# A change to a kernel

A Trainium2 kernel in raw Bass. Each change is traced through the code before it is run; then its result is given, and at the end why.

## The inputs

From the reference program:

~~~python
kernel_name = 'mk_conv_preact_d4_conv_nchw16_r2_c6fa05'
~~~

The reference program's inputs, by name, type and shape:

~~~text
x: float32 [8, 16, 112, 112]
L0_conv_w_qkv: float32 [48, 16]
L0_conv_w_proj: float32 [16, 16]
L0_conv_b_proj: float32 [16]
L0_conv_rel_pos_h: float32 [7, 1]
L0_conv_rel_pos_w: float32 [7, 1]
L1_conv_weight: float32 [16, 144]
L2_conv_W: float32 [4, 4, 48, 48, 3, 3]
L2_conv_b: float32 [4, 4, 48]
L3_conv_weight_int8: float32 [16, 16, 3, 3]
L3_conv_scale_weight: float32 [16]
L3_conv_bias: float32 [16]
~~~

## The kernel

This version passes the check below. Parts that the changes do not touch are left out, as marked.

~~~python
import numpy as np
import concourse.bass as bass
from concourse import mybir
from contextlib import ExitStack
FP32 = mybir.dt.float32
BF16 = mybir.dt.bfloat16
ALU = mybir.AluOpType
ACT = mybir.ActivationFunctionType
AX = mybir.AxisListType
B, CH, H, W = 8, 16, 112, 112
PW = 4
WPX = PW * PW
BLK = 7
BROWS = H // BLK
BP = BLK * CH
WROWS = BROWS // PW
CHUNK = PW * W
NWIN = W // PW
SUBS = 4
SW = NWIN // SUBS
G = H // 2
HG = G // 2
XP = W + 2
EPS = 1e-5
COLS, ROWS = 4, 4
PARTS = {("C", 0): (0, G // 4, G // 2, 3 * G // 4, G), ("I", 0): (0, G // 4, G // 2, 3 * G // 4, G), (3, 1): (0, G // 2, G)}
CONV_BANKS = 4
RIGHT, UP, DOWN = 0, 1, 2
def cell_outs(col, row):
    if col == COLS - 1:
        return [RIGHT] if row == ROWS - 1 else [DOWN]
    return {0: [RIGHT, DOWN], ROWS - 1: [RIGHT, UP]}.get(row, [RIGHT, UP, DOWN])
def cell_inputs(col, row):
    if col == 0:
        return [], [0]
    return [0, 1], ([2] if 0 < row < ROWS - 1 else [])
CELLS = [(c, r) for c in range(COLS) for r in range(ROWS)]
SLOTS = 4
def x_step(n_out):
    return {3: 2, 2: 2, 1: 4}[n_out]
def period(n_out):
    return {3: 4, 2: 2, 1: 4}[n_out]
def turns(n_out):
    return {3: 3, 2: 1, 1: 1}[n_out]
def strip_rows(n_out):
    return {3: 14, 2: 8, 1: 14}[n_out]
def slot_place(n_out, turn, slot):
    x, which = divmod(turn + slot, n_out)
    return turn + x, which
def passes(n_out, pair, single):
    xs = x_step(n_out)
    got = [("pair", x) for x in range(-1, xs + 1)] if pair else []
    return got + ([("single", x) for x in range(-1, xs + 1, 2)] if single else [])
def n_outs(n):
    return len(cell_outs(*CELLS[n])) if n >= 0 else 1
def w_width(n):
    return 32 * x_step(n_outs(n)) * n_outs(n)
def cell_passes(n):
    col, row = CELLS[n]
    return passes(len(cell_outs(col, row)), *cell_inputs(col, row))
W_SIZES = [len(cell_passes(n)) * w_width(n) for n in range(len(CELLS))]
W_FIRST = np.cumsum([0] + W_SIZES).tolist()
CONV1_PASSES = passes(1, [], [0])
def out_place(col, row, out):
    if out == RIGHT:
        return (row, 0)
    if out == UP:
        return (row - 1, 1)
    return (3, 1) if row == 2 and col > 0 else ("C", 0)
CONV1_CELL = 14
STRIPS = []
for _n in range(len(CELLS)):
    STRIPS += [(_n, g, q) for g in range(0, G, strip_rows(n_outs(_n))) for q in range(turns(n_outs(_n)))]
NS = len(STRIPS)
N1 = G // strip_rows(1)
LAST = len(CELLS) - 1
CELL_END = [1 + max(k for k, x in enumerate(STRIPS) if x[0] == n) for n in range(len(CELLS))]
CELL_START = [0] + CELL_END[:-1]
VEC_FIRST, VEC_LAST = 0, 3
VEC_START, VEC_END = CELL_START[VEC_FIRST], CELL_END[VEC_LAST]
NV = VEC_END - VEC_START
ADDED_BASE = 4
def bank_of(k):
    return (k - CELL_START[LAST] if k >= CELL_START[LAST] else k) % CONV_BANKS
def bank_before(k):
    earlier = [j for j in range(k) if bank_of(j) == bank_of(k)]
    return earlier[-1] if earlier else None
def strip_time():
    t, out = 0, []
    for s, g, q in STRIPS:
        if (s, g, q) == (CONV1_CELL, 0, 0):
            t += len(CONV1_PASSES) * G * W // 4
        out.append(t)
        t += len(cell_passes(s)) * strip_rows(n_outs(s)) * W // period(n_outs(s))
    return out, t
STRIP_T, IMAGE_T = strip_time()
NSUB = WROWS * SUBS
SUB0, SUB_DT = 0.183, 0.0318
def side_table(rows):
    rows = sorted(rows)
    table, k = [], 0
    for t in STRIP_T:
        upto = [r for r in rows if r[0] * IMAGE_T <= t]
        table.append(rows[k:len(upto)])
        k = len(upto)
    assert k == len(rows)
    return table
def _at(k):
    return STRIP_T[k] / IMAGE_T - 1e-6
def _between_groups(t):
    return min(_at(k) for k, x in enumerate(STRIPS) if x[2] == 0 and _at(k) >= t)
def _sub_t(j):
    return SUB0 + SUB_DT * j
PE_SIDE = side_table(
    [(_at(CELL_START[4] + 1), 0, "mean0", 0), (_at(CELL_START[4] + 2), 0, "var0", 0)]
    + [(_between_groups(_sub_t(SUBS * k) - 0.040), 1, "qkv", k) for k in range(WROWS)]
    + [(_between_groups(_sub_t(SUBS * k + SUBS - 1) + 0.075), 2, "proj", k) for k in range(WROWS)]
    + [(0.765, 3, "mean1", 0), (0.775, 3, "var1", 0)])
ACT_SIDE = side_table(
    [(_sub_t(SUBS * k) - 0.060, 0, "norm", k) for k in range(WROWS)]
    + [(_between_groups(_sub_t(SUBS * k) - 0.040) + 0.005, 1, "qkv", k) for k in range(WROWS)]
    + [(_sub_t(j) + 0.021, 2, "exp", j) for j in range(NSUB)])
def conv_block(nc, x, wqkv, wproj, bproj, rel_bias, w1, wc, bc, w3, sw3, b3, g_blk, g_pair, g_own, ident, out):
    ctx = ExitStack()
    with ctx:
        def sb(name, shape, dt=FP32):
            return ctx.enter_context(nc.sbuf_tensor(name, shape, dt))
        def sem(name):
            return ctx.enter_context(nc.semaphore(name))
        x1_dram = nc.dram_tensor("x1_scratch", [CH, H, W], FP32, kind="Internal").ap()
        x3_dram = nc.dram_tensor("x3_scratch", [B, 2 * CH, G * W], FP32, kind="Internal").ap()
        prm_dram = nc.dram_tensor("prm_scratch", [3, B * 2 * CH], FP32, kind="Internal").ap()
        P = [sb(f"pair{r}", [128, G, XP]) for r in range(ROWS)]
        C = sb("single", [128, G, XP])
        XR = sb("stream", [64, G, W])
        X2, X1 = XR[0:32], XR[32:64]
        w_conv = [sb(f"w_cells{k}", [128, max(W_SIZES)]) for k in range(2)]
        w_c1 = sb("w_conv1", [128, len(CONV1_PASSES) * 128])
        b_cell = sb("b_cells", [128, 3 * len(CELLS)])
        wq_sb = sb("w_qkv_sb", [BP, 3, BP])
        wp_sb = sb("w_proj_sb", [BP, BP])
        bp_sb = sb("b_proj_sb", [BP, 1])
        relb = sb("rel_bias_sb", [BP, WPX * WPX])
        gb = sb("g_blk_sb", [BP, BP])
        gp = sb("g_pair_sb", [BP, 64])
        go = sb("g_own_sb", [64, 64])
        zero_row = sb("zero_row", [CH, XP])
        minus_half = sb("minus_half", [128, B])
        X = sb("x_block", [BP, BROWS * W])
        QKV = sb("qkv", [BP, 2, 3, CHUNK])
        E = sb("scores", [BP, 2, SW, WPX * WPX])
        mx = sb("score_max", [BP, SW * WPX])
        den = sb("softmax_sum", [BP, SW * WPX])
        num = sb("weighted_sum", [BP, SW * WPX])
        att = sb("att", [BP, 2, CHUNK])
        st0 = sb("stats0", [BP, WROWS, 6])
        st2 = sb("stats2", [64, 4 * N1, 6])
        mv0 = sb("meanvar0", [BP, 2])
        mv1 = sb("meanvar1", [BP, 2])
        mv2 = sb("meanvar2", [64, 2])
        cur3 = sb("meanvar3", [32, 4])
        all3 = sb("meanvar3_all", [32, 4, B])
        nm0 = sb("norm0", [BP, 4])
        nm1 = sb("norm1", [64, 4])
        nm2 = sb("norm2", [64, 4])
        nm3 = sb("norm3", [32, 4, B])
        dev1 = sb("deviation1", [BP, 1])
        ext = sb("extremes", [32, 2, B])
        prmF = sb("prm_last", [128, 2, 2])
        scF = sb("scale_last", [128, 8])
        swF = sb("sw_last", [128, 2])
        conv_bank = [ctx.enter_context(nc.psum_tensor(f"conv_bank{k}", [128, 512], FP32))
                     for k in range(CONV_BANKS)]
        side_ps = ctx.enter_context(nc.psum_tensor("side_banks", [128, 3, 512], FP32))
        stat_ps = ctx.enter_context(nc.psum_tensor("stat_bank", [128, 512], FP32))
        relw = E[:, 0, 0, :]
        STAT = stat_ps[:, CHUNK:512]
        first_E = [E[:, 0], E[:, 1]] + [
            P[1][:].rearrange("p g x -> p (g x)")[0:BP, h * SW * WPX * WPX:(h + 1) * SW * WPX * WPX]
            .rearrange("p (w a) -> p w a", w=SW) for h in range(2)]
        eye = w_conv[1][0:BP, 0:BP]
        first_max = [mx, num]
        def row_max(m):
            return m[:].unsqueeze(2).to_broadcast([BP, SW * WPX, WPX])
        def first_sum(kind, j):
            return conv_bank[2 * (kind == "num") + j % 2][0:BP, 0:SW * WPX]
        flat = [t[:].rearrange("p g x -> p (g x)") for t in (*P, C)]
        XF = [flat[t][:, 0:G * W] for t in range(2)]
        VF = flat[2]
        Q = [flat[3].bitcast(BF16)[:, t * G * XP:(t + 1) * G * XP].rearrange("p (g x) -> p g x", g=G)
             for t in range(2)]
        QH = [flat[4].bitcast(BF16)[:, t * G * XP:(t + 1) * G * XP].rearrange("p (g x) -> p g x", g=G)
# ... lines 193 to 232 left out
        x3_stored = sem("x3_stored")
        halo = {(t, g): [sem(f"halo_{t}_{g}_{h}") for h in range(len(PARTS.get((t, g), (0, G))) - 1)]
                for t, g in [(r, g) for r in range(ROWS) for g in range(2)] + [("C", 0), ("I", 0)]}
        amax_ready = sem("amax_ready")
# ... lines 237 to 254 left out
        reads = {}
        for s in range(-1, len(CELLS)):
            if s <= 0:
                filled["in", s] = ("I", 0), n_batches["I", 0]
                n_batches["I", 0] += 1
                keys = [("I", 0)]
            else:
                pair, single = cell_inputs(*CELLS[s])
                keys = [(CELLS[s][1], g) for g in pair] + [("C", 0)] * len(single)
            reads[s] = [(k, n_batches[k] - 1) for k in keys]
            if 0 <= s < LAST:
                for o in cell_outs(*CELLS[s]):
                    key = out_place(*CELLS[s], o)
                    filled[s, o] = key, n_batches[key]
                    n_batches[key] += 1
        def part_rows(key, h):
            return PARTS.get(key, (0, G))[h:h + 2]
        def edges(key, h):
            lo, hi = part_rows(key, h)
            return [(0, 0)] * (lo == 0) + [(G - 1, 16)] * (hi == G)
        def halo_dmas(key, h):
            n = len(edges(key, h))
            return {"C": 5, "I": 5 + 2 * n, 0: 2 + n}.get(key[0], 2)
        def halo_value(i, key, batch, h):
            return (i * n_batches[key] + (batch + 1)) * halo_dmas(key, h) * 16
        def tensor_of(key):
            return {"C": C, "I": P[0]}.get(key[0]) or P[key[0]]
        def wait_relu(eng, i, k):
            eng.wait_ge(relu_done, i * NS + k + 1)
            if VEC_START <= k < VEC_END:
                if eng is nc.sync:
                    eng.sem_inc(sp_held, 1)
                eng.wait_ge(vec_relu_done, i * NV + k - VEC_START + 1)
        def wait_strip(eng, i, k):
            n, g, turn = STRIPS[k]
            eng.wait_ge(conv_done, i * NS + k - turn + turns(n_outs(n)))
            for key, batch in reads[n] if n < LAST and turn == 0 else []:
                if tensor_of(key) in [tensor_of(filled[n, o][0]) for o in cell_outs(*CELLS[n])]:
                    for h in range(1, len(halo[key])):
                        if g <= part_rows(key, h)[0] - 1 < g + strip_rows(n_outs(n)):
                            eng.wait_ge(halo[key][h], halo_value(i, key, batch, h))
        def slot_operands(k, slot):
            n, g, turn = STRIPS[k]
            outs, ng = cell_outs(*CELLS[n]), strip_rows(n_outs(n))
            x, which = slot_place(len(outs), turn, slot)
            at = slice(32 * slot, 32 * slot + 32)
            src = conv_bank[bank_of(k)][at, 0:ng * W // period(len(outs))].rearrange("p (g j) -> p g j", g=ng)
            if n == LAST:
                dst = src
            else:
                key = filled[n, outs[which]][0]
                dst = pixels(tensor_of(key), 32 * key[1], 32 * key[1] + 32, g, n, x)
            b = 3 * n + outs[which]
            return dst, src, b_cell[at, b:b + 1]
        def pixels(T, lo, hi, g, s, x):
            step = period(n_outs(s))
            return T[lo:hi, g:g + strip_rows(n_outs(s)), 1 + x:1 + x + W - step + 1:step]
        block = ctx.enter_context(nc.Block())
        @block.sync
        def _(sp):
            def load_x(i):
                sp.dma_start(X[:],
                             x[i].rearrange("c (k r) w -> k c (r w)", k=BLK)).then_inc(x_in, 16)
            def store_x1(i):
                sp.wait_ge(x1_ready, (i + 1) * WROWS)
                if not (isinstance(i, int) and i == 0):
                    sp.wait_ge(x1_in, i * 2 * 16)
                sp.dma_start(x1_dram.rearrange("c (k r) w -> k c (r w)", k=BLK),
                             X[:]).then_inc(x1_stored, 16)
            def fetch_x1(i):
                if not (isinstance(i, int) and i == 0):
                    sp.wait_ge(moved, i)
                    sp.sem_inc(sp_held, 1)
                sp.wait_ge(x1_stored, (i + 1) * 16)
                for r in range(2):
                    sp.dma_start(X1[r * CH:(r + 1) * CH],
                                 x1_dram.rearrange("c (g r) w -> c g r w", r=2)[:, :, r, :]
                                 ).then_inc(x1_in, 16)
            def send_halos(key, h):
                T = tensor_of(key)
                own = 32 * key[1]
                lo, hi = part_rows(key, h)
                top, bot = max(lo, 1), min(hi, G - 1)
                s = halo[key][h]
                if key[0] not in ("C", "I"):
                    at = 64 + own
                    sp.dma_start(T[at:at + 16, top:hi, :], T[own + 16:own + 32, top - 1:hi - 1, :]).then_inc(s, 16)
                    sp.dma_start(T[at + 16:at + 32, lo:bot, :], T[own:own + 16, lo + 1:bot + 1, :]).then_inc(s, 16)
                    for g, p in edges(key, h) if key[0] == 0 else []:
                        sp.dma_start(T[at + p:at + p + 16, g, :], zero_row[:]).then_inc(s, 16)
                    return
                sp.dma_start(T[32:48, top:hi, :], T[16:32, top - 1:hi - 1, :]).then_inc(s, 16)
                sp.dma_start(T[48:64, lo:bot, :], T[0:16, lo + 1:bot + 1, :]).then_inc(s, 16)
                sp.dma_start(T[64:96, lo:hi, 0:XP - 1], T[0:32, lo:hi, 1:XP]).then_inc(s, 16)
                sp.dma_start(T[96:112, top:hi, 0:XP - 1], T[16:32, top - 1:hi - 1, 1:XP]).then_inc(s, 16)
                sp.dma_start(T[112:128, lo:bot, 0:XP - 1], T[0:16, lo + 1:bot + 1, 1:XP]).then_inc(s, 16)
                for g, p in edges(key, h) if key[0] == "I" else []:
                    for at in (32 + p, 96 + p):
                        sp.dma_start(T[at:at + 16, g, :], zero_row[:]).then_inc(s, 16)
            def load_w(n):
                sp.dma_start(w_conv[n % 2][:, 0:W_SIZES[n]], wc[:, W_FIRST[n]:W_FIRST[n + 1]]).then_inc(w_in[n % 2], 16)
            def input_halos(i, s):
                for h in range(4):
                    sp.wait_ge(c_ready, i * 8 + 4 * (s + 1) + h + 1)
                    send_halos(("I", 0), h)
            def main(i, side, ahead):
                for n, (col, row) in enumerate(CELLS):
                    keys = [filled[n, o][0] for o in reversed(cell_outs(col, row))] if n < LAST else []
                    for end in range(G // 4, G + 1, G // 4):
                        parts = [(key, h) for key in keys for h in range(len(halo[key]))
                                 if part_rows(key, h)[1] == end]
                        if parts:
                            rows = min(end + 1, G)
                            strips = -(-rows // strip_rows(n_outs(n))) * turns(n_outs(n))
                            wait_relu(sp, i, CELL_START[n] + strips - 1)
                        for key, h in parts:
# ... lines 371 to 375 left out
                    if n == CONV1_CELL - 2 and side is not None:
                        input_halos(side, -1)
                        if ahead is not None:
                            load_x(ahead)
                    if n + 2 < len(CELLS) or side is not None:
                        sp.wait_ge(conv_done, i * NS + CELL_END[n])
                        load_w((n + 2) % len(CELLS))
                    if n == CONV1_CELL and side is not None:
                        input_halos(side, 0)
                sp.wait_ge(added, ADDED_BASE + (i + 1) * N1)
                sp.dma_start(x3_dram[i], X2.rearrange("p g w -> p (g w)")).then_inc(x3_stored, 16)
            load_x(0)
            for dst, src in ((gb[:], g_blk), (wq_sb[:], wqkv), (relb[:], rel_bias[0].partition_broadcast(BP)),
                             (relw, rel_bias[1].partition_broadcast(BP)), (wp_sb[:], wproj),
                             (bp_sb[:], bproj), (gp[:], g_pair), (go[:], g_own), (w_c1[:], w1), (b_cell[:], bc),
                             (swF[:, 0:1], sw3), (swF[:, 1:2], b3), (eye, ident)):
                sp.dma_start(dst, src).then_inc(consts_in, 16)
            store_x1(0)
            fetch_x1(0)
# ... lines 395 to 409 left out
            sp.wait_ge(amax_ready, 1)
            for k, src in enumerate((nm3[:, 2, :], nm3[:, 3, :], ext[:, 0, :])):
                sp.dma_start(prm_dram[k].rearrange("(p b) -> p b", p=32), src).then_inc(prm_out, 16)
            sp.wait_ge(prm_out, 48)
            sp.dma_start(amaxF, prm_dram[2].partition_broadcast(128)).then_inc(prm_in, 16)
# ... lines 415 to 419 left out
            for t in range(2):
                for h in range(2):
                    sp.wait_ge(q_ready, t * N1 + (HG // 14 + 1 if h == 0 else N1))
                    lo, hi = h * HG, (h + 1) * HG
                    top, bot = max(lo, 1), min(hi, G - 1)
                    for o in range(0, 128, 32):
                        sp.dma_start(QH[t][o:o + 16, top:hi, :], Q[t][o + 16:o + 32, top - 1:hi - 1, :]
                                     ).then_inc(q_halo[t][h], 16)
                        sp.dma_start(QH[t][o + 16:o + 32, lo:bot, :], Q[t][o:o + 16, lo + 1:bot + 1, :]
# ... lines 429 to 441 left out
        def _(pool):
            pool.memset(minus_half[:], -0.5).then_inc(half_set, 1)
            pool.wait_ge(half_set, 1)
            def clear(ap, counted, n):
                if n:
                    pool.wait_ge(counted, n)
                pool.memset(ap, 0.0).then_inc(counted, 1)
                return n + 1
            def rstd(i, k, nm, n):
                p = nm.shape[0]
                s = norm_sems[k]
                pool.wait_ge(s["base_ready"], i + 1)
                nc.gpsimd.tensor_tensor(nm[:, 2], nm[:, 1], minus_half[0:p, 0:n],
                                        ALU.pow).then_inc(s["rstd_done"], 1)
            rstd(0, 0, nm0[:].rearrange("p (k n) -> p k n", n=1), 1)
            n = 0
            for T in (P[0], P[2], P[3], C, P[1]):
                if T is P[1]:
                    for j in range(NSUB):
                        ea = first_E[j % 4].rearrange("p w (a b) -> p (w a) b", a=WPX)
                        pool.wait_ge(*((scores_ready, j) if j else (zeroed, n)))
                        pool.wait_ge(first_max_ready, j + 1)
                        nc.gpsimd.tensor_tensor(ea, ea, row_max(first_max[j % 2]), ALU.subtract).then_inc(scores_ready, 1)
                    pool.wait_ge(first_num_done, NSUB)
                n = clear(T[:, :, 0:XP:XP - 1], zeroed, n)
                for lo in ((64, 96) if T is not C else (32, 96)):
                    for g in (0, G - 1):
                        n = clear(T[lo:lo + 32, g, 1:XP - 1], zeroed, n)
            n = clear(zero_row[:], zeroed, n)
            pool.wait_ge(zeroed, n)
            rstd(0, 1, nm1[:].rearrange("p (k n) -> p k n", n=1), 1)
            rstd(0, 2, nm2[:].rearrange("p (k n) -> p k n", n=1), 1)
            with pool.Fori(0, B - 1) as b:
                rstd(b + 1, 0, nm0[:].rearrange("p (k n) -> p k n", n=1), 1)
                rstd(b + 1, 1, nm1[:].rearrange("p (k n) -> p k n", n=1), 1)
                rstd(b + 1, 2, nm2[:].rearrange("p (k n) -> p k n", n=1), 1)
            pool.wait_ge(conv_done, B * NS)
            n = 0
            for t in range(2):
                for T in (Q[t], QH[t]):
                    n = clear(T[:, :, 0:XP:XP - 1], q_zeroed, n)
                for g in (0, G - 1):
                    n = clear(QH[t][:, g, 1:XP - 1], q_zeroed, n)
            pool.wait_ge(q_zeroed, n)
            rstd(0, 3, nm3[:], B)
        @block.scalar
        def _(act):
            def side_step(i, kind, k):
# ... lines 490 to 495 left out
                elif kind == "qkv":
                    act.wait_ge(qkv_done, i * WROWS + k + 1)
                    act.wait_ge(att_ready, i * NSUB + SUBS * max(k - 1, 0))
                    nc.scalar.activation(QKV[:, k % 2], side_ps[0:BP, :, 0:CHUNK], ACT.Copy
                                         ).then_inc(qkv_ready, 1)
                else:
                    act.wait_ge(scores_ready, i * NSUB + k + 1)
                    e = first_E[k % 4] if isinstance(i, int) else E[:, k % 2]
                    nc.scalar.activation(e, e, ACT.Exp).then_inc(exp_done, 1)
            def conv_input(i, s, parts=(0, 1, 2, 3)):
                k, nm = (1, nm1) if s < 0 else (2, nm2)
                if 0 in parts:
                    act.wait_ge(norm_sems[k]["norm_ready"], i + 1)
                    if s < 0:
                        act.wait_ge(x1_in, (i + 1) * 32)
                edges = [0, *(q * G // 4 + 1 for q in (1, 2, 3)), G]
                for lo, hi in [(edges[q], edges[q + 1]) for q in parts]:
                    nc.scalar.activation(P[0][0:32, lo:hi, 1:W + 1], X1[:, lo:hi, :], ACT.Identity,
                                         bias=nm[32:64, 3:4], scale=nm[32:64, 2:3]).then_inc(c_ready, 1)
            def main(i, side):
                for k, (n, g, turn) in enumerate(STRIPS):
                    if side is not None:
                        for _, _, kind, j in ACT_SIDE[k]:
# ... lines 519 to 523 left out
                    wait_strip(act, i, k)
                    for slot in range(SLOTS // 2 if VEC_START <= k < VEC_END else SLOTS):
                        dst, src, bias = slot_operands(k, slot)
                        done = nc.scalar.activation(dst, src, ACT.Relu, bias=bias)
                    done.then_inc(relu_done, 1)
            act.wait_ge(consts_in, N_CONST * 16)
            side_step(0, "norm", 0)
# ... lines 531 to 550 left out
                                         ).then_inc(v_ready, 1)
            for s in range(28):
                act.wait_ge(conv3_done, s + 1)
                ps = conv_bank[s % CONV_BANKS][:, 0:4 * W]
                nc.scalar.activation(ps, ps, ACT.Identity, bias=swF[:, 1:2], scale=scF[:, 6:7]).then_inc(scaled, 1)
        @block.tensor
        def _(pe):
            def mean_step(i, k, mv, gmat, p, n=1):
                s = norm_sems[k]
                pe.wait_ge(s["meanvar_ready"], i + 1)
                nc.tensor.matmul(STAT[0:p, 0:n], gmat, mv[:, 0:n], start=True, stop=True).then_inc(s["mean_done"], 1)
            def var_step(i, k, mv, gmat, p, n=1):
                s = norm_sems[k]
                pe.wait_ge(s["spread_ready"], i + 1)
                nc.tensor.matmul(STAT[0:p, 0:2 * n], gmat, mv[:, 0:2 * n], start=True, stop=True
                                 ).then_inc(s["var_done"], 1)
            def side_step(i, kind, k):
                if kind == "mean0":
                    mean_step(i, 0, mv0, gb[:], BP)
                elif kind == "var0":
                    var_step(i, 0, mv0, gb[:], BP)
                elif kind == "mean1":
                    mean_step(i, 1, mv1, gb[:], BP)
                elif kind == "var1":
                    var_step(i, 1, mv1, gp[:], 64)
                elif kind == "qkv":
                    pe.wait_ge(xn_ready, i * WROWS + k + 1)
                    pe.wait_ge(qkv_ready, i * WROWS + k)
                    rhs = att[:, k % 2, :].rearrange("p (i w j) -> p w i j", i=PW, j=PW)
                    for o in range(3):
                        done = nc.tensor.matmul(side_ps[0:BP, o, 0:CHUNK], wq_sb[:, o, :], rhs, start=True, stop=True)
                    done.then_inc(qkv_done, 1)
                else:
                    pe.wait_ge(att_ready, i * NSUB + SUBS * (k + 1))
                    pe.wait_ge(x1_ready, i * WROWS + k)
                    rhs = att[:, k % 2, :].rearrange("p (w i j) -> p i w j", i=PW, j=PW)
                    nc.tensor.matmul(stat_ps[0:BP, 0:CHUNK], wp_sb[:], rhs, start=True, stop=True
                                     ).then_inc(proj_done, 1)
            def conv_strip(s, g, turn, ps, T_of, w):
                todo = CONV1_PASSES if s < 0 else cell_passes(s)
                for q, (kind, x) in enumerate(todo):
                    m = q * w_width(s) + 32 * turn
                    rhs = pixels(T_of(kind), 0, 128, g, s, turn + x)
                    done = nc.tensor.matmul(ps[:, 0:strip_rows(n_outs(s)) * W // period(n_outs(s))],
                                            w[:, m:m + 32 * SLOTS], rhs, start=q == 0, stop=q == len(todo) - 1)
                return done
            def wait_rows(i, s, g):
                ng = strip_rows(n_outs(s))
                for key, batch in reads[s]:
                    for h in range(len(halo[key])):
                        if g <= part_rows(key, h)[0] < g + ng:
                            pe.wait_ge(halo[key][h], halo_value(i, key, batch, h))
            def conv1(i):
                pe.wait_ge(qkv_ready, (i + 1) * WROWS)
                for n in range(N1):
                    wait_rows(i, -1, 14 * n)
                    if n >= 3:
                        pe.wait_ge(added1, i * N1 + n - 2)
                    conv_strip(-1, 14 * n, 0, side_ps[:, n % 3, :], lambda kind: P[0], w_c1).then_inc(conv1_done, 1)
            def norm2(i):
                mean_step(i, 2, mv2[32:64], go[32:64, :], 64)
                var_step(i, 2, mv2[32:64], go[32:64, :], 64)
            def main(i, side):
                for k, (s, g, turn) in enumerate(STRIPS):
                    if side is not None:
                        for _, _, kind, j in PE_SIDE[k]:
                            side_step(side, kind, j)
                        if k == CELL_START[CONV1_CELL]:
                            conv1(side)
                        if k == CELL_END[CONV1_CELL] - 1:
                            norm2(side)
                    if turn == 0:
                        wait_rows(i, s, g)
                    if k == CELL_START[s]:
                        pe.wait_ge(w_in[s % 2], (i * 8 + s // 2 + 1) * 16)
                    if k >= CONV_BANKS:
                        wait_relu(pe, i, bank_before(k))
                    else:
                        pe.wait_ge(added, ADDED_BASE + i * N1 - N1 + k + 1)
                    conv_strip(s, g, turn, conv_bank[bank_of(k)],
                               lambda kind: P[0] if s == 0 else C if kind == "single" else P[CELLS[s][1]],
                               w_conv[s % 2]).then_inc(conv_done, 1)
            pe.wait_ge(consts_in, N_CONST * 16)
            def first_sums(kind, j, done_sem):
                e = first_E[j % 4].rearrange("p w (a b) -> p (w a) b", b=WPX)
                for b in range(WPX):
                    done = nc.tensor.matmul(first_sum(kind, j), eye, e[:, :, b], start=b == 0, stop=b == WPX - 1)
                done.then_inc(done_sem, 1)
            side_step(0, "mean0", 0)
            side_step(0, "var0", 0)
            side_step(0, "qkv", 0)
            def first_den(j):
                pe.wait_ge(exp_done, j + 1)
                if j >= 2:
                    pe.wait_ge(att_ready, j - 1)
                first_sums("den", j, first_den_done)
# ... lines 647 to 673 left out
            for s in range(28):
# ... lines 675 to 679 left out
                for q in range(6):
                    T, dx = (Q, QH)[q // 3][t], q % 3
                    done = nc.tensor.matmul(conv_bank[s % CONV_BANKS][:, 0:4 * W], w3b[:, q * 128:(q + 1) * 128],
                                            T[:, g:g + 4, dx:dx + W], start=q == 0, stop=q == 5)
                done.then_inc(conv3_done, 1)
        @block.vector
        def _(dve):
            class Chain:
                def __init__(self, s, per_image):
                    self.s, self.per, self.n, self.i = s, per_image, 0, 0
                def start(self, i):
                    self.i, self.n = i, 0
                def inc(self, ins):
                    self.n += 1
                    return ins.then_inc(self.s, 1)
                def wait(self):
                    dve.wait_ge(self.s, self.i * self.per + self.n)
                def hold(self):
                    self.wait()
                    dve.sem_inc(held, 1)
                def end(self):
                    assert self.n == self.per, self.n
# ... lines 702 to 705 left out
            def norm(i, k, ch, mv, dev, nm, n=1, base=0):
# ... lines 707 to 712 left out
                ch.wait()
                nc.vector.tensor_tensor(mv[:, n:2 * n], mv[:, n:2 * n], dev, ALU.add).then_inc(s["spread_ready"], 1)
                dve.wait_ge(s["var_done"], i + 1)
                ch.inc(nc.vector.tensor_copy(nm[:, 0:n], STAT[0:po, 0:n]))
                nc.vector.tensor_scalar(nm[:, n:2 * n], STAT[0:po, n:2 * n], EPS, None, ALU.add
                                        ).then_inc(s["base_ready"], 1)
                dve.wait_ge(s["rstd_done"], i + 1)
# ... lines 720 to 722 left out
            def block_stats(k, mv, ch):
                for c in range(WROWS):
                    chunk_stats(ch, c)
                aggregate(k, mv, ch)
            def chunk_stats(ch, c):
                ch.inc(nc.vector.bn_stats(st0[:, c, :], X[:, c * CHUNK:(c + 1) * CHUNK]))
            def aggregate(k, mv, ch):
                ch.hold()
                nc.vector.bn_aggr(mv[:], st0[:].rearrange("p c k -> p (c k)")).then_inc(norm_sems[k]["meanvar_ready"], 1)
            def products(i, j, side, e):
                k, s = divmod(j, SUBS)
                if s == 0:
                    dve.wait_ge(qkv_ready, i * WROWS + k + 1)
                lo, hi = s * SW * WPX, (s + 1) * SW * WPX
                shape = [BP, SW, WPX, WPX]
                q = QKV[:, k % 2, 0, lo:hi].rearrange("p (w a) -> p w a", a=WPX).unsqueeze(3).to_broadcast(shape)
                key = QKV[:, k % 2, 1, lo:hi].rearrange("p (w a) -> p w a", a=WPX).unsqueeze(2).to_broadcast(shape)
                e4 = e.rearrange("p w (a b) -> p w a b", a=WPX)
                side.inc(nc.vector.tensor_tensor(e4, q, key, ALU.mult))
                side.wait()
                side.inc(nc.vector.tensor_tensor(e, e, relb[:].unsqueeze(1).to_broadcast([BP, SW, WPX * WPX]), ALU.add))
                side.wait()
            def scores(i, j):
                e = E[:, j % 2]
                ea = e.rearrange("p w (a b) -> p (w a) b", a=WPX)
                products(i, j, side, e)
                dve.wait_ge(scores_ready, i * NSUB + j)
                side.inc(nc.vector.tensor_reduce(mx[:], ea, AX.X, ALU.max))
                side.wait()
                nc.vector.tensor_tensor(ea, ea, row_max(mx), ALU.subtract).then_inc(scores_ready, 1)
            def weigh(i, j):
                k, s = divmod(j, SUBS)
                lo, hi = s * SW * WPX, (s + 1) * SW * WPX
                e = E[:, j % 2]
                ea = e.rearrange("p w (a b) -> p (w a) b", a=WPX)
                e4 = e.rearrange("p w (a b) -> p w a b", a=WPX)
                v = QKV[:, k % 2, 2, lo:hi].rearrange("p (w a) -> p w a", a=WPX).unsqueeze(2).to_broadcast([BP, SW, WPX, WPX])
                dve.wait_ge(att_ready, i * NSUB + j)
                dve.wait_ge(exp_done, i * NSUB + j + 1)
                side.inc(nc.vector.tensor_reduce(den[:], ea, AX.X, ALU.add))
                side.wait()
                side.inc(nc.vector.tensor_tensor(e4, e4, v, ALU.mult))
                side.inc(nc.vector.reciprocal(den[:], den[:]))
                side.wait()
                side.inc(nc.vector.tensor_reduce(num[:], ea, AX.X, ALU.add))
                if s == 0:
                    dve.wait_ge(proj_done, i * WROWS + max(k - 1, 0))
                side.wait()
                nc.vector.tensor_tensor(att[:, k % 2, lo:hi], num[:], den[:], ALU.mult).then_inc(att_ready, 1)
            def residual(i, k):
                dve.wait_ge(proj_done, i * WROWS + k + 1)
                xc = X[:, k * CHUNK:(k + 1) * CHUNK]
                nc.vector.scalar_tensor_tensor(xc, stat_ps[0:BP, 0:CHUNK], bp_sb[:, 0:1], xc, ALU.add, ALU.add
                                               ).then_inc(x1_ready, 1)
            def add_strip(ps, xv, g, done_sem):
                for xo in range(4):
                    src = ps[32 * xo:32 * xo + 32, 0:14 * W // 4].rearrange("p (g j) -> p g j", g=14)
                    done = nc.vector.tensor_tensor(xv[:, g:g + 14, xo:W:4], src, xv[:, g:g + 14, xo:W:4], ALU.add)
                done.then_inc(done_sem, 1)
            def stream_stats(ch, xv, st, n):
                rows = xv.rearrange("p g w -> p (g w)")
                size = 14 * W // 4
                for c in range(4):
                    lo = (4 * n + c) * size
                    ch.inc(nc.vector.bn_stats(st[:, 4 * n + c, :], rows[:, lo:lo + size]))
            def empty_banks(i, first, end):
                for k in range(first, end):
                    wait_strip(dve, i, k)
                    for slot in range(SLOTS // 2, SLOTS):
                        dst, src, bias = slot_operands(k, slot)
                        done = nc.vector.tensor_scalar(dst, src, bias, 0.0, ALU.add, ALU.max)
                    done.then_inc(vec_relu_done, 1)
            def first_scores(j):
                products(0, j, first, first_E[j % 4])
                if j >= 2:
                    dve.wait_ge(scores_ready, j - 1)
                nc.vector.tensor_reduce(first_max[j % 2][:], first_E[j % 4].rearrange("p w (a b) -> p (w a) b", a=WPX),
                                        AX.X, ALU.max).then_inc(first_max_ready, 1)
            def first_weigh(j):
                k, s = divmod(j, SUBS)
                lo, hi = s * SW * WPX, (s + 1) * SW * WPX
                e4 = first_E[j % 4].rearrange("p w (a b) -> p w a b", a=WPX)
                v = QKV[:, k % 2, 2, lo:hi].rearrange("p (w a) -> p w a", a=WPX).unsqueeze(2).to_broadcast([BP, SW, WPX, WPX])
                dve.wait_ge(first_den_done, j + 1)
                nc.vector.tensor_tensor(e4, e4, v, ALU.mult).then_inc(first_weighted, 1)
            def first_divide(j):
                k, s = divmod(j, SUBS)
                lo, hi = s * SW * WPX, (s + 1) * SW * WPX
                if j:
                    dve.wait_ge(att_ready, j)
                first.inc(nc.vector.reciprocal(den[:], first_sum("den", j)))
                if s == 0 and k > 1:
                    dve.wait_ge(proj_done, k - 1)
                dve.wait_ge(first_num_done, j + 1)
                first.wait()
                nc.vector.tensor_tensor(att[:, k % 2, lo:hi], first_sum("num", j), den[:], ALU.mult).then_inc(att_ready, 1)
            def first_attention():
                first.start(0)
                dve.wait_ge(x_in, 16)
                block_stats(0, mv0, first)
# ... lines 823 to 885 left out
            def move_stream(i):
                dve.wait_ge(x3_stored, (i + 1) * 16)
                nc.vector.tensor_copy(X2, X1).then_inc(moved, 1)
            def main(i, side_image, finished):
                if side_image is not None:
                    attention(side_image, i, finished)
                else:
                    empty_banks(i, VEC_START, VEC_END)
                    finish(finished)
                    move_stream(finished)
                dve.wait_ge(moved, i + 1)
                for n in range(N1):
                    k = CELL_START[LAST] + n
                    dve.wait_ge(relu_done, i * NS + k + 1)
                    add_strip(conv_bank[bank_of(k)], X2, 14 * n, added)
            dve.sem_inc(added, ADDED_BASE)
            dve.wait_ge(consts_in, N_CONST * 16)
            nc.vector.tensor_tensor(relb[:], relb[:], relw, ALU.add).then_inc(relb_ready, 1)
            dve.wait_ge(relb_ready, 1)
            first_attention()
# ... lines 906 to 922 left out
            for k in range(2):
                last.inc(nc.vector.tensor_tensor(ext[:, k, :], ext[:, k, :], shift3, ALU.add))
            last.wait()
            nc.vector.scalar_tensor_tensor(ext[:, 0, :], ext[:, 1, :], -1.0, ext[:, 0, :], ALU.mult, ALU.max
# ... lines 927 to 943 left out
            for t in range(2):
                for c in range(N1):
# ... lines 946 to 949 left out
                    nc.vector.tensor_scalar(Q[t][:, 14 * c:14 * (c + 1), 1:W + 1], v.rearrange("p (g w) -> p g w", w=W),
                                            ROUND, ROUND, ALU.add, ALU.subtract).then_inc(q_ready, 1)
            for s in range(28):
                t, g = s // 14, 4 * (s % 14)
                xc = XF[t][:, g * W:(g + 4) * W]
                dve.wait_ge(scaled, s + 1)
                nc.vector.tensor_tensor(xc, conv_bank[s % CONV_BANKS][:, 0:4 * W], xc, ALU.add).then_inc(summed, 1)
N_CONST = 13
N_ZERO = 5 * 5 + 1
N_QZERO = 8
ROUND = 1.5 * 2.0 ** 23
SIDE_CHAIN = 2 * (WROWS + 3) + NSUB * 7 + 4 * N1 + 3
MAIN_CHAIN = 4 * N1 + 4
def _stationary(w, outs, chans, xs, kind, xo):
    n_out = len(outs)
    lhs = np.zeros((128, 32 * xs * n_out), w.dtype)
    for blk in range(8):
        if kind == "pair":
            half, grp, s, sh = blk // 4, blk // 2 % 2, blk % 2, 0
        else:
            sh, half, s, grp = blk // 4, blk // 2 % 2, blk % 2, 0
        ri = (-1, 2)[s] if half else s
        xi = xo + sh
        ch = 16 * chans[grp]
        for xq in range(xs):
            kx = xi - xq + 1
            if not 0 <= kx < 3 or xi > xs:
                continue
            for q, o in enumerate(outs):
                for ro in range(2):
                    ky = ri - ro + 1
                    if 0 <= ky < 3:
                        m = 32 * (xq * n_out + q) + 16 * ro
                        lhs[16 * blk:16 * blk + 16, m:m + 16] = w[16 * o:16 * o + 16, ch:ch + 16, ky, kx].T
    return lhs
def _arrays(a):
    f = np.float32
    x = a["x"]
    wqkv = np.zeros((BP, 3, BP), f)
    wproj = np.zeros((BP, BP), f)
    for k in range(BLK):
        s = slice(k * CH, (k + 1) * CH)
        for o in range(3):
            wqkv[s, o, s] = a["L0_conv_w_qkv"][o * CH:(o + 1) * CH].T
        wproj[s, s] = a["L0_conv_w_proj"].T
    grid = np.stack(np.meshgrid(np.arange(PW), np.arange(PW), indexing="ij")).reshape(2, -1)
    idx = grid[:, :, None] - grid[:, None, :] + (PW - 1)
    rel = np.stack([a["L0_conv_rel_pos_h"][idx[0].ravel(), 0], a["L0_conv_rel_pos_w"][idx[1].ravel(), 0]])
    w1 = a["L1_conv_weight"].reshape(CH, CH, 3, 3)
    w1s = np.stack([_stationary(w1, [0], [0, 0], 4, kind, xo) for kind, xo in CONV1_PASSES], 1).reshape(128, -1)
    wc = []
    for n, (col, row) in enumerate(CELLS):
        outs = cell_outs(col, row)
        pair, single = cell_inputs(col, row)
        xs = x_step(len(outs))
        for kind, xo in cell_passes(n):
            chans = pair if kind == "pair" else single * 2
            wc.append(_stationary(a["L2_conv_W"][col, row], outs, chans, xs, kind, xo))
    bc = np.tile(a["L2_conv_b"].reshape(len(CELLS) * 3, CH).T, (2 * SLOTS, 1))
    w3 = np.zeros((128, 6, 128), f)
    w8 = a["L3_conv_weight_int8"]
    for q in range(6):
        half, kx = q // 3, q % 3
        for m in range(4):
            for s in range(2):
                ri = (-1, 2)[s] if half else s
                for ro in range(2):
                    if 0 <= ri - ro + 1 < 3:
                        w3[m * 32 + 16 * s:m * 32 + 16 * s + 16, q, m * 32 + 16 * ro:m * 32 + 16 * ro + 16] = (
                            w8[:, :, ri - ro + 1, kx].T)
    group = np.arange(CH) // 2
    same = (group[:, None] == group[None, :]).astype(f)
    g_blk = np.tile(same, (BLK, BLK)) / (2 * BLK)
    g_pair = np.tile(same, (BLK, 4)) / (2 * BLK)
    g_own = np.kron(np.ones((2, 1)), np.tile(same, (2, 4))) / 4
    return {
        "x": x, "wqkv": wqkv, "wproj": wproj, "bproj": np.tile(a["L0_conv_b_proj"], BLK)[:, None],
        "rel_bias": rel, "w1": w1s, "wc": np.concatenate(wc, 1), "bc": bc, "w3": w3.reshape(128, -1),
        "sw3": np.tile(a["L3_conv_scale_weight"], 8)[:, None], "b3": np.tile(a["L3_conv_bias"], 8)[:, None],
        "g_blk": g_blk.astype(f), "g_pair": g_pair.astype(f), "g_own": g_own.astype(f),
        "ident": np.eye(BP, dtype=f),
    }
def kernel(**inputs):
    import concourse.bacc as _bacc
    from concourse.bass_utils import run_bass_kernel_spmd as _run
    nc = _bacc.Bacc("TRN2", target_bir_lowering=False, num_devices=1)
    arrays = {f"in_{n}": np.ascontiguousarray(v) for n, v in
              _arrays({n: np.asarray(v) for n, v in inputs.items()}).items()}
    args = [nc.dram_tensor(n, v.shape, mybir.dt.from_np(v.dtype), kind="ExternalInput").ap()
            for n, v in arrays.items()]
    args.append(nc.dram_tensor("out_dram", (B, CH, H, W), FP32, kind="ExternalOutput").ap())
    conv_block(nc, *args)
    r = _run(nc, [arrays], core_ids=[0])
    return r.results[0]["out_dram"]
~~~

## The check

Each version is built for the chip and then run in the instruction-level simulator with its race detector on. The run must end, and the outputs must be finite and agree with the reference within bounds. A version can fail by a data race, a semaphore race, a deadlock, NaN or inf, wrong values, a read of memory that it has not written, or a refusal by the build. The simulator fills memory that was never written with NaN and refuses most reads of bytes that still belong to an earlier tile.

## Change 1, to the kernel above

~~~diff
--- before.py
+++ after.py
@@ -37,7 +37,7 @@
 CELLS = [(c, r) for c in range(COLS) for r in range(ROWS)]
 SLOTS = 4
 def x_step(n_out):
-    return {3: 2, 2: 2, 1: 4}[n_out]
+    return {3: 2, 2: 2, 1: 1}[n_out]
 def period(n_out):
     return {3: 4, 2: 2, 1: 4}[n_out]
 def turns(n_out):
@@ -46,7 +46,13 @@
     return {3: 14, 2: 8, 1: 14}[n_out]
 def slot_place(n_out, turn, slot):
     x, which = divmod(turn + slot, n_out)
-    return turn + x, which
+    return turn + x * x_pitch(n_out), which
+def x_pitch(n_out):
+    return W // SLOTS if n_out == 1 else 1
+def col_tiles(n_out):
+    return SLOTS if n_out == 1 else 1
+def pixel_step(n_out):
+    return 1 if n_out == 1 else period(n_out)
 def passes(n_out, pair, single):
     xs = x_step(n_out)
     got = [("pair", x) for x in range(-1, xs + 1)] if pair else []
@@ -89,9 +95,9 @@
     t, out = 0, []
     for s, g, q in STRIPS:
         if (s, g, q) == (CONV1_CELL, 0, 0):
-            t += len(CONV1_PASSES) * G * W // 4
+            t += 2 * len(CONV1_PASSES) * G * W // 4
         out.append(t)
-        t += len(cell_passes(s)) * strip_rows(n_outs(s)) * W // period(n_outs(s))
+        t += len(cell_passes(s)) * strip_rows(n_outs(s)) * W // period(n_outs(s)) * (2 if col_tiles(n_outs(s)) > 1 else 1)
     return out, t
 STRIP_T, IMAGE_T = strip_time()
 NSUB = WROWS * SUBS
@@ -135,7 +141,7 @@
         XR = sb("stream", [64, G, W])
         X2, X1 = XR[0:32], XR[32:64]
         w_conv = [sb(f"w_cells{k}", [128, max(W_SIZES)]) for k in range(2)]
-        w_c1 = sb("w_conv1", [128, len(CONV1_PASSES) * 128])
+        w_c1 = sb("w_conv1", [128, len(CONV1_PASSES) * w_width(-1)])
         b_cell = sb("b_cells", [128, 3 * len(CELLS)])
         wq_sb = sb("w_qkv_sb", [BP, 3, BP])
         wp_sb = sb("w_proj_sb", [BP, BP])
@@ -307,8 +313,9 @@
             b = 3 * n + outs[which]
             return dst, src, b_cell[at, b:b + 1]
         def pixels(T, lo, hi, g, s, x):
-            step = period(n_outs(s))
-            return T[lo:hi, g:g + strip_rows(n_outs(s)), 1 + x:1 + x + W - step + 1:step]
+            step = pixel_step(n_outs(s))
+            n = W // period(n_outs(s))
+            return T[lo:hi, g:g + strip_rows(n_outs(s)), 1 + x:1 + x + (n - 1) * step + 1:step]
         block = ctx.enter_context(nc.Block())
         @block.sync
         def _(sp):
@@ -590,9 +597,12 @@
                 todo = CONV1_PASSES if s < 0 else cell_passes(s)
                 for q, (kind, x) in enumerate(todo):
                     m = q * w_width(s) + 32 * turn
-                    rhs = pixels(T_of(kind), 0, 128, g, s, turn + x)
-                    done = nc.tensor.matmul(ps[:, 0:strip_rows(n_outs(s)) * W // period(n_outs(s))],
-                                            w[:, m:m + 32 * SLOTS], rhs, start=q == 0, stop=q == len(todo) - 1)
+                    tiles = col_tiles(n_outs(s))
+                    cols = 32 * SLOTS // tiles
+                    for c in range(tiles):
+                        rhs = pixels(T_of(kind), 0, 128, g, s, turn + x + c * x_pitch(n_outs(s)))
+                        done = nc.tensor.matmul(ps[c * cols:(c + 1) * cols, 0:strip_rows(n_outs(s)) * W // period(n_outs(s))],
+                                                w[:, m:m + cols], rhs, start=q == 0, stop=q == len(todo) - 1)
                 return done
             def wait_rows(i, s, g):
                 ng = strip_rows(n_outs(s))
@@ -777,7 +787,8 @@
             def add_strip(ps, xv, g, done_sem):
                 for xo in range(4):
                     src = ps[32 * xo:32 * xo + 32, 0:14 * W // 4].rearrange("p (g j) -> p g j", g=14)
-                    done = nc.vector.tensor_tensor(xv[:, g:g + 14, xo:W:4], src, xv[:, g:g + 14, xo:W:4], ALU.add)
+                    own = xv[:, g:g + 14, xo * x_pitch(1):(xo + 1) * x_pitch(1)]
+                    done = nc.vector.tensor_tensor(own, src, own, ALU.add)
                 done.then_inc(done_sem, 1)
             def stream_stats(ch, xv, st, n):
                 rows = xv.rearrange("p g w -> p (g w)")
@@ -996,7 +1007,7 @@
     idx = grid[:, :, None] - grid[:, None, :] + (PW - 1)
     rel = np.stack([a["L0_conv_rel_pos_h"][idx[0].ravel(), 0], a["L0_conv_rel_pos_w"][idx[1].ravel(), 0]])
     w1 = a["L1_conv_weight"].reshape(CH, CH, 3, 3)
-    w1s = np.stack([_stationary(w1, [0], [0, 0], 4, kind, xo) for kind, xo in CONV1_PASSES], 1).reshape(128, -1)
+    w1s = np.stack([_stationary(w1, [0], [0, 0], x_step(1), kind, xo) for kind, xo in CONV1_PASSES], 1).reshape(128, -1)
     wc = []
     for n, (col, row) in enumerate(CELLS):
         outs = cell_outs(col, row)
~~~

### Trace

1. The hunks in order.
- `x_step(1)` goes from 4 to 1. `w_width`, `passes`, `W_SIZES`, `W_FIRST` and `CONV1_PASSES` follow.
- `slot_place` gains `x_pitch` (28 for one output, else 1). `col_tiles` (4 or 1) and `pixel_step` (1 or period) are new.
- `strip_time` has new costs, so `STRIP_T`, `IMAGE_T`, `PE_SIDE` and `ACT_SIDE` move.
- `w_c1` becomes `len(CONV1_PASSES) * w_width(-1)` wide.
- `pixels` takes 28 adjacent columns for one output.
- `conv_strip` issues four matmuls per pass into partitions 32c..32c+31 of one bank.
- `add_strip` adds each quadrant to 28 adjacent columns of X1 or X2.
- `w1s` is built with `x_step(1)`. No semaphore name or increment changes.

2. Passes and weights. With one output, pair passes are x = -1, 0, 1 and single passes are -1, 1. `w_width` is 32, so cells 12 and 15 need 3·32 = 96 columns, cells 13 and 14 need 5·32 = 160, and conv1 needs 64. `_stationary` now returns [128, 32] per pass. The host concatenation and `W_FIRST` use the same sizes. `m = q * w_width(s) + 32 * turn` with turn 0 gives 0, 32, ..., 128, and `w[:, m:m + 32]` ends at 160 in cells 13 and 14 and at 64 in `w_c1`. Three-output cells still set the maximum, 6·192 = 1152, so `w_conv` keeps its width. The host and device widths agree.

3. Are all three taps covered exactly once? Pair: `kx = xi - xq + 1` with xq = 0 gives 0, 1, 2. Single at xo = -1: sh 0 gives kx 0 and sh 1 gives kx 1. Single at xo = 1: sh 0 gives kx 2; sh 1 has xi = 2, which exceeds xs = 1, so its rows stay zero. Each tap appears once.

4. Columns read. `pixels` takes `1+x : 1+x+28`. Tile 0 at x = -1 reads 0..27. Tile 1 at x = 0 reads 29..56. Tile 3 at x = 84+1 reads 86..113, the last column of XP = 114. No read leaves the row.

5. Does the single pass now meet an unwritten column 113? The shifted DMAs write only `0:XP - 1` on partitions 64..127. The single passes formerly ended at column 112, so this is a new read. Column 113 is zeroed on all partitions by `clear(T[:, :, 0:XP:XP - 1], zeroed, n)` for P[0] and C alike. Later pair halos on P[0] copy whole rows, whose column 113 is zero, and `zero_row` is zero. Those earlier halo DMAs are met by PE's own `wait_rows` in the row-0 cells before conv1. The weight there is zero and the data finite, so no NaN product arises. The first use follows the memset because the halo DMAs copy columns 0 and 113 of the same memset's output; the printed lines omit the wait that orders them. Writer and value are settled; that first wait is unseen.

6. Where the results go. Tile c computes image columns 28c..28c+27 into quadrant c, 14·28 = 392 fp32 = 1568 bytes, inside 2 KiB. `slot_place(1, 0, slot)` gives (28·slot, 0). `slot_operands` reads partitions 32·slot and writes columns 1+28·slot onward, both shaped [32, 14, 28]. Slot 3 writes 85..112. For the last cell, `dst = src` leaves the bank layout and `add_strip` adds quadrant xo to columns 28xo..28xo+27. Four slots cover 112 columns. Two- and three-output cells keep pitch 1 and their old step, so they are unaltered.

7. Does one tile's `start` clear another's partial sum? At q = 0 each of c = 0..3 starts, all in the same bank. The Trainium skill's PSUM page states that the zero region on trn2 is the bank times the quadrants the matmul writes, and that groups in different quadrants are independent. Each output is exactly one quadrant, so no neighbour's bits change. Later passes accumulate only in their own quadrant.

8. Operand legality and completion. The stationary operand is [128, 32], the moving one [128, 14, 28], and outputs start at 0, 32, 64, 96. The Trainium skill's TensorE page allows output partitions `32j:32j+32` as column tiles and says matmuls complete in program order, so the single `.then_inc` on the last (q last, c = 3) covers all four. All use the same 128 rows, so the row-tile collision does not arise. ACT and DVE still wait on `conv_done` or `conv1_done`, or on `relu_done` for the last cell's add, and reuse still waits on `wait_relu`, `added` or `added1`.

9. In-place cell 13 reads and writes C. Strip g reads rows g..g+13 at every column and writes those same rows after `conv_done`. The next strip reads rows from g+14. Halo partitions are guarded by `halo_value` waits keyed on rows only. The column layout does not enter, so these hazards are closed.

10. Side tables. New `IMAGE_T` is 194432 + 9408 + 15680 + 6272 + 15680 + 9408 = 250880, formerly 246176. Cell starts are: 4 at .125, 5 at .175, 6 at .2875, 7 at .4, 8 at .45, 9 at .5, 10 at .6125, 11 at .725, 12 at .775. PE order is mean0 .132, var0 .139, qkv0 .146, qkv1 .2875, proj0 .372, qkv2 .4, proj1 .486, qkv3 .528, proj2 .6125, proj3 .739, then mean1 .768 and var1 about .775. All rows find a strip, so the assertion in `side_table` holds.

11. Could the shifts make a cycle? ACT norm0 falls at cell 4's first strip. PE reaches mean0 and var0 one and two strips later, and four banks let it run that far before needing the held relu. proj0 needs `att_ready` 4, whose exp 3 is on ACT at .299, before .372. proj1 needs exp 7 at .427, before .486. proj3 needs exp 15 at .681, before .739. ACT qkv3 at about .533 needs att 8, again exp 7. var1 sits at .775 exactly, a rounding tie, so it lands on strip 0 or 1 of cell 12. Either precedes conv1 at cell 14. No cycle appears in the printed waits. DVE's interleaving in attention and the placement of `conv_input` are left out.

12. `w_c1` shrinks from 384 to 64 fp32 columns. Does anything else live in it? The printed lines use it only for the load and conv1. `w3b` needs 768 columns and its definition is left out, so an alias there cannot be tested. SBUF use otherwise falls.

13. Weighing. Nothing traced fails: taps, columns, quadrants and waits agree. The riskiest new access is the set of four starting groups in one bank, closed by the output slice `ps[c * cols:(c + 1) * cols, ...]`, one whole quadrant each. Next is column 113, closed by the `0:XP:XP - 1` clear. The residual risks are the unseen home of `w3b` and the unseen DVE order. The forecast is that the version passes.

Verdict before the run: it passes the check (chance of passing: 84 in 100).

### Result

The version passed the check. It also gave the right result on a Trainium2 chip.

## Why change 1 passed

A near version deadlocked:

~~~text
DeadlockException: Deadlock detected!
simulate(): machine quiescent with 13 timeline(s) still parked — deadlock:
  Core 0: ACT waits for DVE, DVE waits for PE, PE waits for ACT.
  The program has branches, so an instruction said to be still to come may never run.
  Core 0: ACT is stuck at I-8993 (FusedRegOps, just before kernel.py:501): norm_ready0 (Sem126) is 1 and must be >= 2. DVE I-7281 (TensorScalarPtr, kernel.py:731) would add 1, but comes 6 instructions after I-7271, where DVE is stuck; 1 more instruction would add to it.
  Core 0: DVE is stuck at I-7271 (TensorTensor, kernel.py:720): mean_done0 (Sem121) is 1 and must be >= 2. PE I-4438 (Matmult, kernel.py:5
~~~

From that version to this one:

~~~diff
--- before.py
+++ after.py
@@ -96,7 +96,7 @@
     for s, g, q in STRIPS:
         if (s, g, q) == (CONV1_CELL, 0, 0):
-            t += len(CONV1_PASSES) * G * W // 4
+            t += 2 * len(CONV1_PASSES) * G * W // 4
         out.append(t)
-        t += len(cell_passes(s)) * strip_rows(n_outs(s)) * W // period(n_outs(s))
+        t += len(cell_passes(s)) * strip_rows(n_outs(s)) * W // period(n_outs(s)) * (2 if col_tiles(n_outs(s)) > 1 else 1)
     return out, t
 STRIP_T, IMAGE_T = strip_time()
~~~

The change could most easily have broken in the schedule. Side steps are placed at fractions of `IMAGE_T`, except that `mean0` and `var0` are pinned to the second and third strips of cell 4. Cutting the passes of the one-output cells (6 to 3 and 9 to 5) and of conv1 (3 to 2) without the factor 2 gives `IMAGE_T` 222656. ACT's norm 0, at 0.183 - 0.060 = 0.123 of that (about 27387), then lands before cell 3's fourth strip (time 27776).

PE must issue all of cell 3 and one strip of cell 4 before `mean0`. With four banks, the last of these needs the relu of exactly that fourth strip, through `wait_relu(pe, i, bank_before(k))`. This matches the message: ACT waits on `norm_ready0`, DVE waits on `mean_done0`, and PE waits for ACT. The printed part of the message does not name PE's semaphore; the code makes it `relu_done` for that strip.

The line ending `* (2 if col_tiles(n_outs(s)) > 1 else 1)`, with the doubled conv1 term, gives 250880. The threshold is then about 30858, past cell 3's last strip (30464), so norm 0 falls at cell 4's first strip (31360). The last strip before `var0` needs only the relu of cell 3's fifth strip. The deciding rule comes from the code; the message confirms the cycle.

The four starting groups in one bank are safe because each `ps[c * cols:(c + 1) * cols, ...]` is one whole quadrant, per the Trainium skill's PSUM page.

The trace in hindsight. The forecast was right. Step 11 decided it: norm 0 at "cell 4's first strip", with four banks covering PE's path to `mean0` and `var0`. Its strip times and step 10's sum 250880 recount correctly.

The ranking in step 13 put the four starting groups first, although the near version shows the side-table timing was the tightest place. The trace did not work out what the doubled cost terms prevent.

Steps 5, 11 and 12 left doubts on left-out lines: the wait before column 113's first use, DVE's order, and the home of `w3b`. The pass settles them for the simulator, and the correct chip run showed no harm from them.

To carry over. When a change alters the pass count or width that feeds a cost model placing cross-engine steps, recompute where each fractional step lands relative to the steps pinned to fixed strips. Then count whether the PSUM banks let the matmul engine reach its pinned step before it needs a relu from the engine that is already waiting.
